# Order of the ScalarE work within one turn of the layer-norm and routing phase (`layer_norms`, `keep`)

A Trainium2 kernel in raw Bass, reviewed for correctness before it was run.

## The reference

~~~python
import numpy as np
import jax
import jax.numpy as jnp
def _softmax(x, axis=-1):
    return jax.nn.softmax(x, axis=axis)
def _gelu(x):
    return jax.nn.gelu(x, approximate=True)
def _silu(x):
    return jax.nn.silu(x)
def _sigmoid(x):
    return jax.nn.sigmoid(x)
def _layernorm(x, axis=-1, eps=1e-05):
    m = jnp.mean(x, axis=axis, keepdims=True)
    v = jnp.var(x, axis=axis, keepdims=True)
    return (x - m) / jnp.sqrt(v + eps)
def _scatter_add(tgt, idx, src, axis=0):
    return tgt.at[idx].add(src)
def _segment_sum(src, seg, n):
    return jax.ops.segment_sum(src, seg, n)
kernel_name = 'mk_sandwich_d1_jaxref_r4_22767d'
def setup_inputs(seed: int=0):
    np.random.seed(seed)
    _w = jnp.asarray
    def _L0_attn_setup():
        import jax, jax.numpy as jnp
        import numpy as np
        B, T, C = (1, 1024, 512)
        H = 16
        D = C // H
        BLOCK = 64
        WINDOW = 256
        DILATION = 64
        GLOBAL_TOKENS = 128
        ROPE_BASE = 10000.0
        SCALE = 1.0 / np.sqrt(D)
        def _rope(x):
            t = jnp.arange(x.shape[2], dtype=jnp.float32)
            inv_freq = 1.0 / ROPE_BASE ** (jnp.arange(0, D, 2, dtype=jnp.float32) / D)
            freqs = jnp.outer(t, inv_freq)
            emb = jnp.concatenate([freqs, freqs], axis=-1)
            cos = jnp.cos(emb)[None, None].astype(x.dtype)
            sin = jnp.sin(emb)[None, None].astype(x.dtype)
            x1, x2 = jnp.split(x, 2, axis=-1)
            rot = jnp.concatenate([-x2, x1], axis=-1)
            return x * cos + rot * sin
        def _token_mask(seq_len):
            nb = (seq_len + BLOCK - 1) // BLOCK
            bp = jnp.arange(nb)
            qb, kb = (bp[:, None], bp[None, :])
            dist = qb - kb
            window_blocks = WINDOW // BLOCK
            window_mask = (dist >= 0) & (dist <= window_blocks)
            global_blocks = max(1, GLOBAL_TOKENS // BLOCK)
            global_mask = kb < global_blocks
            dilation_blocks = max(1, DILATION // BLOCK)
            dilated_mask = kb % dilation_blocks == 0
            causal_mask = kb <= qb
            block_mask = (window_mask | global_mask | dilated_mask) & causal_mask
            tok = jnp.repeat(jnp.repeat(block_mask, BLOCK, axis=0), BLOCK, axis=1)
            return tok[:seq_len, :seq_len]
        key = jax.random.key(seed)
        ks = jax.random.split(key, 5)
        x = jax.random.normal(ks[0], (B, T, C), dtype=jnp.float32)
        w_q = jax.random.normal(ks[1], (C, C), dtype=jnp.float32) * 0.02
        w_k = jax.random.normal(ks[2], (C, C), dtype=jnp.float32) * 0.02
        w_v = jax.random.normal(ks[3], (C, C), dtype=jnp.float32) * 0.02
        w_o = jax.random.normal(ks[4], (C, C), dtype=jnp.float32) * 0.02
        return {'x': x, 'w_q': w_q, 'w_k': w_k, 'w_v': w_v, 'w_o': w_o}
    _L0_attn_in = _L0_attn_setup()
    def _L0_ffn_setup():
        import jax, jax.numpy as jnp
        import numpy as np
        B, S, H = (2, 512, 512)
        E, K, F = (32, 4, 352)
        FS = 1408
        EPS = 1e-06
        CAP = 256
        key = jax.random.key(seed)
        ks = jax.random.split(key, 10)
        s = 0.02
        return {'hidden_states': jax.random.normal(ks[0], (B, S, H), jnp.float32), 'w_norm': 1.0 + 0.02 * jax.random.normal(ks[1], (H,), jnp.float32), 'w_router': s * jax.random.normal(ks[2], (H, E), jnp.float32), 'w_gate': s * jax.random.normal(ks[3], (E, H, F), jnp.float32), 'w_up': s * jax.random.normal(ks[4], (E, H, F), jnp.float32), 'w_down': s * jax.random.normal(ks[5], (E, F, H), jnp.float32), 'sw_gate': s * jax.random.normal(ks[6], (H, FS), jnp.float32), 'sw_up': s * jax.random.normal(ks[7], (H, FS), jnp.float32), 'sw_down': s * jax.random.normal(ks[8], (FS, H), jnp.float32), 'w_shared_gate': s * jax.random.normal(ks[9], (H, 1), jnp.float32)}
    _L0_ffn_in = _L0_ffn_setup()
    _d = {'L0_attn_x': _L0_attn_in['x'], 'L0_attn_w_q': _L0_attn_in['w_q'], 'L0_attn_w_k': _L0_attn_in['w_k'], 'L0_attn_w_v': _L0_attn_in['w_v'], 'L0_attn_w_o': _L0_attn_in['w_o'], 'L0_ffn_w_norm': _L0_ffn_in['w_norm'], 'L0_ffn_w_router': _L0_ffn_in['w_router'], 'L0_ffn_w_gate': _L0_ffn_in['w_gate'], 'L0_ffn_w_up': _L0_ffn_in['w_up'], 'L0_ffn_w_down': _L0_ffn_in['w_down'], 'L0_ffn_sw_gate': _L0_ffn_in['sw_gate'], 'L0_ffn_sw_up': _L0_ffn_in['sw_up'], 'L0_ffn_sw_down': _L0_ffn_in['sw_down'], 'L0_ffn_w_shared_gate': _L0_ffn_in['w_shared_gate']}
    _x0 = _d['L0_attn_x']
    _d['L0_attn_x'] = jax.random.normal(jax.random.fold_in(jax.random.key(seed), 1), (1, 2048, 512), dtype=_x0.dtype)
    del _x0
    return _d
def reference(L0_attn_x, L0_attn_w_q, L0_attn_w_k, L0_attn_w_v, L0_attn_w_o, L0_ffn_w_norm, L0_ffn_w_router, L0_ffn_w_gate, L0_ffn_w_up, L0_ffn_w_down, L0_ffn_sw_gate, L0_ffn_sw_up, L0_ffn_sw_down, L0_ffn_w_shared_gate):
    def _L0_attn_ref(x, w_q, w_k, w_v, w_o):
        import jax, jax.numpy as jnp
        import numpy as np
        B, T, C = (1, 1024, 512)
        H = 16
        D = C // H
        BLOCK = 64
        WINDOW = 256
        DILATION = 64
        GLOBAL_TOKENS = 128
        ROPE_BASE = 10000.0
        SCALE = 1.0 / np.sqrt(D)
        def _rope(x):
            t = jnp.arange(x.shape[2], dtype=jnp.float32)
            inv_freq = 1.0 / ROPE_BASE ** (jnp.arange(0, D, 2, dtype=jnp.float32) / D)
            freqs = jnp.outer(t, inv_freq)
            emb = jnp.concatenate([freqs, freqs], axis=-1)
            cos = jnp.cos(emb)[None, None].astype(x.dtype)
            sin = jnp.sin(emb)[None, None].astype(x.dtype)
            x1, x2 = jnp.split(x, 2, axis=-1)
            rot = jnp.concatenate([-x2, x1], axis=-1)
            return x * cos + rot * sin
        def _token_mask(seq_len):
            nb = (seq_len + BLOCK - 1) // BLOCK
            bp = jnp.arange(nb)
            qb, kb = (bp[:, None], bp[None, :])
            dist = qb - kb
            window_blocks = WINDOW // BLOCK
            window_mask = (dist >= 0) & (dist <= window_blocks)
            global_blocks = max(1, GLOBAL_TOKENS // BLOCK)
            global_mask = kb < global_blocks
            dilation_blocks = max(1, DILATION // BLOCK)
            dilated_mask = kb % dilation_blocks == 0
            causal_mask = kb <= qb
            block_mask = (window_mask | global_mask | dilated_mask) & causal_mask
            tok = jnp.repeat(jnp.repeat(block_mask, BLOCK, axis=0), BLOCK, axis=1)
            return tok[:seq_len, :seq_len]
        Bc, Tc, Cc = x.shape
        q = (x @ w_q.T).reshape(Bc, Tc, H, D).transpose(0, 2, 1, 3)
        k = (x @ w_k.T).reshape(Bc, Tc, H, D).transpose(0, 2, 1, 3)
        v = (x @ w_v.T).reshape(Bc, Tc, H, D).transpose(0, 2, 1, 3)
        q = _rope(q)
        k = _rope(k)
        scores = jnp.einsum('bhqd,bhkd->bhqk', q, k) * SCALE
        tok_mask = _token_mask(Tc)
        scores = jnp.where(tok_mask[None, None], scores, -jnp.inf)
        attn = jax.nn.softmax(scores, axis=-1)
        ctx = jnp.einsum('bhqk,bhkd->bhqd', attn, v)
        ctx = ctx.transpose(0, 2, 1, 3).reshape(Bc, Tc, Cc)
        return ctx @ w_o.T
    def _L0_ffn_ref(hidden_states, w_norm, w_router, w_gate, w_up, w_down, sw_gate, sw_up, sw_down, w_shared_gate):
        import jax, jax.numpy as jnp
        import numpy as np
        B, S, H = (2, 512, 512)
        E, K, F = (32, 4, 352)
        FS = 1408
        EPS = 1e-06
        CAP = 256
        inp = hidden_states
        xf = inp.astype(jnp.float32)
        var = jnp.mean(xf * xf, axis=-1, keepdims=True)
        x = (w_norm * (xf * jax.lax.rsqrt(var + EPS))).astype(inp.dtype)
        Bq, Sq, Hq = x.shape
        x = x.reshape(-1, Hq)
        T = Bq * Sq
        logits = x @ w_router
        probs = jax.nn.softmax(logits.astype(jnp.float32), axis=-1)
        w_topk, sel = jax.lax.top_k(probs, K)
        w_topk = w_topk.astype(x.dtype)
        flat_e = sel.reshape(-1)
        order = jnp.argsort(flat_e)
        sorted_e = flat_e[order]
        counts = jnp.zeros((E,), jnp.int32).at[flat_e].add(1)
        starts = jnp.cumsum(counts) - counts
        pos = jnp.arange(T * K) - starts[sorted_e]
        tok = order // K
        valid = pos < CAP
        dest = jnp.where(valid, pos, CAP)
        buf = jnp.zeros((E, CAP + 1, Hq), x.dtype).at[sorted_e, dest].set(x[tok])
        buf = buf[:, :CAP]
        g = jnp.einsum('ech,ehf->ecf', buf, w_gate)
        u = jnp.einsum('ech,ehf->ecf', buf, w_up)
        y = jnp.einsum('ecf,efh->ech', jax.nn.silu(g) * u, w_down)
        wv = w_topk.reshape(-1)[order] * valid.astype(x.dtype)
        gath = y[sorted_e, jnp.minimum(pos, CAP - 1)]
        out = jnp.zeros((T, Hq), x.dtype).at[tok].add(gath * wv[:, None])
        sh = jax.nn.silu(x @ sw_gate) * (x @ sw_up) @ sw_down
        sh = jax.nn.sigmoid(x @ w_shared_gate) * sh
        out = out + sh
        return inp + out.reshape(Bq, Sq, Hq)
    x = L0_attn_x
    x = x + _layernorm(_L0_attn_ref(_layernorm(x, axis=-1), L0_attn_w_q, L0_attn_w_k, L0_attn_w_v, L0_attn_w_o), axis=-1)
    x = x + _layernorm(_L0_ffn_ref(_layernorm(x, axis=-1), L0_ffn_w_norm, L0_ffn_w_router, L0_ffn_w_gate, L0_ffn_w_up, L0_ffn_w_down, L0_ffn_sw_gate, L0_ffn_sw_up, L0_ffn_sw_down, L0_ffn_w_shared_gate), axis=-1)
    return x
_drawn_inputs = setup_inputs
def setup_inputs(seed=0):
    import zlib
    import numpy as np
    out = dict(_drawn_inputs(seed))
    spreads = {}
    factors = {'L0_ffn_w_norm': 8.0,
     'L0_ffn_w_router': 8.0,
     'L0_ffn_w_gate': 8.0,
     'L0_ffn_w_up': 8.0,
     'L0_ffn_w_down': 8.0,
     'L0_ffn_sw_gate': 3.537,
     'L0_ffn_sw_up': 3.52,
     'L0_ffn_sw_down': 3.51,
     'L0_ffn_w_shared_gate': 8.0}
    for name, (base, spread) in spreads.items():
        noise = np.random.default_rng([zlib.crc32(name.encode()), seed]).standard_normal(out[name].shape)
        drawn = base * np.exp(spread * noise) if base else spread * noise
        out[name] = jnp.asarray(drawn.astype(out[name].dtype))
    for name, factor in factors.items():
        out[name] = (out[name] * factor).astype(out[name].dtype)
    return out
~~~

## The kernel before

This version passed the check below.

Parts that the change does not touch are left out, as marked.

~~~python
from contextlib import ExitStack
import concourse.bass as bass
from concourse import mybir
P = 128
F32 = mybir.dt.float32
F32R = mybir.dt.float32r
BF16 = mybir.dt.bfloat16
I32 = mybir.dt.int32
U32 = mybir.dt.uint32
ALU = mybir.AluOpType
ACT = mybir.ActivationFunctionType
AX = mybir.AxisListType
ds = bass.ds
T, C = 2048, 512
NT, KC = T // P, C // P
H, D = 16, 32
HG = P // D
NG = H // HG
QC = 512
NQ = T // QC
QT = QC // P
HALF = 64
BIG = -1.0e30
LN_EPS, RMS_EPS = 1e-5, 1e-6
E, K, F, CAP = 32, 4, 352, 256
FS = 1408
NFS = FS // P
FT = [(0, 128), (128, 128), (256, 96)]
SLOTS = E * CAP
ST = CAP // P
PRODUCTS = ((0, 0), (0, 1), (1, 0))
# ... lines 32 to 42 left out
class Mem:
    def __init__(self, nc, ctx):
        self.nc, self.ctx = nc, ctx
    def sb(self, name, shape, dt=F32):
        return self.ctx.enter_context(self.nc.sbuf_tensor(name, shape, dt))
    def ps(self, name, shape, dt=F32):
        return self.ctx.enter_context(self.nc.psum_tensor(name, shape, dt))
    def sem(self, name):
        return self.ctx.enter_context(self.nc.semaphore(name))
# ... lines 52 to 56 left out
def norm_and_transpose(nc, x_dram, identity_dram, tables, ident, neg_half, xnT):
    NB = 4
# ... lines 59 to 132 left out
def interleave(pieces, steps, units, ahead, last_added, parts):
    MATMUL, FULL_PRECISION, VECTOR = 0.215 / QC, 0.86 / QC, 0.61 / QC
    TURN, ROWS = 0.3, 5.0
# ... lines 136 to 140 left out
    def unit():
# ... lines 142 to 148 left out
        use += 1
        if not maxima or maxima[0][1] != qc:
            order.append(("negmax", qc))
            dve += 0.8
# ... lines 153 to 170 left out
    for piece in pieces:
        what, qc, *at = piece
        if what == "scores" and at == [0, 0] and qc:
            while qc not in rows_ready:
                if not turn_or_unit(pe):
                    pe += 0.05
            while pe < rows_ready[qc] and maxima:
                if not turn_or_unit(pe):
                    pe += 0.05
        while turn_or_unit(pe + 0):
# ... lines 181 to 184 left out
        else:
            w = QC - steps[qc][at[0]][1]
            pe += MATMUL * w + 0.03 if what == "scores" else FULL_PRECISION * w / parts[qc][at[0]] + 0.12
            if what == "values" and qc == NQ - 1 and at[0] in last_added[1:] and at[1] == 0:
                dve += 2 * VECTOR * w
    assert not maxima and not turns
    return order
def head_columns(w_dram, at):
    return w_dram.rearrange("(k p) n -> p k n", p=P)[:, :, at]
def attention(nc, wq_t, wk_t, wv_t, ctx_dram, ident, xnT, cos, sin, rotate, wq, wk, wv):
# ... lines 195 to 212 left out
    V_AHEAD = 2 * (NT - QT - len(units[0]) // 2)
# ... lines 214 to 228 left out
    HALF_IN = 2 * 3 * HG * 16
    M_ROW = 3 * D
    with ExitStack() as ctx:
# ... lines 232 to 347 left out
        def _(pe):
            with pe.Fori(0, NG) as g:
# ... lines 350 to 372 left out
                def max_unit(qc, n, use):
# ... lines 374 to 376 left out
                    last = pe.matmul(mx[:, use % 2, 0:w], stack[0][j][0:M_ROW, qt * P:(qt + 1) * P],
                                     stack[1][j][0:M_ROW, kc * QC:kc * QC + w], start=True, stop=not diagonal)
                    if diagonal:
                        last = pe.matmul(mx[:, use % 2, w - P:w], first_half[:], second_big[:],
# ... lines 381 to 388 left out
                def scores(qc, i, j):
# ... lines 390 to 396 left out
                    last = pe.matmul(st[:, j, q0:QC], stack[1][j][0:M_ROW + 2, kt * P:(kt + 1) * P],
                                     stack[0][j][0:M_ROW + 2, qc * QC + q0:(qc + 1) * QC],
                                     start=True, stop=not diagonal)
                    if diagonal:
                        last = pe.matmul(st[:, j, q0:q0 + P], second_half[:], first_big[:],
# ... lines 402 to 418 left out
                def sum_probs(qc, i, part):
                    cols = part_of(qc, i, part)
                    s = first_step[qc] + i
                    for j in range(HG):
                        last = pe.matmul(den[j * D:(j + 1) * D, cols], ones[:], probs[s % 2][:, j, cols],
                                         start=(i == 0),
                                         stop=(i == len(steps[qc]) - 1 and not added_steps[qc]))
                    if part == parts[qc][i] - 1:
                        last.then_inc(pv_done, 1)
# ... lines 428 to 509 left out
                                was = s - 2 - first_step[in_chunk]
                                if was in added_steps[in_chunk][1:]:
                                    for by in range(2):
                                        if n_adds[by][in_chunk]:
                                            act.wait_ge(summed[by],
                                                        adds(g, by, in_chunk, added_steps[in_chunk].index(was)))
                            act.activation(probs[s % 2][:, heads, q0:QC], st[:, heads, q0:QC], ACT.Exp,
                                           scale=scale).then_inc(exp_done, 1)
                        if i in added_steps[qc][:1]:
                            if sums_of(qc) == 0:
                                act.wait_ge(split_done, g * n_rope + n_rope)
                            else:
                                act.wait_ge(den_done, g * n_sums + sums_of(qc))
                            act.wait_ge(exp_done, g * (2 * n_steps) + (2 * s + 2))
                            act.copy(sums[:, :, q0:QC], probs[s % 2][:, :, q0:QC]).then_inc(sums_begun, 1)
        @block.vector
        def _(dve):
            dve.memset(tops[:], -3.0e38).then_inc(zeros_set, 1)
            dve.memset(spread[:], 0.0).then_inc(zeros_set, 1)
            dve.wait_ge(zeros_set, 2)
            dve.sem_inc(mx_free, 2)
            for started in (w_in, v_projected, pv_done, ctx_ready, max_rows_in, *stack_in, *ctx_stored):
                dve.sem_inc(started, 1)
            per = 2 * n_rope + 5 * NQ
            with dve.Fori(0, NG) as g:
                c = Chain(dve, chain, g * per)
                for u in range(n_rope):
                    b, (s, tc) = u % 2, rope_units[u]
                    cols = slice(tc * QC, (tc + 1) * QC)
                    dve.wait_ge(rotated, g * n_rope + (u + 1))
                    c.link(dve.tensor_tensor(by_sin[:, b], st[:, b], sin[:, cols], ALU.mult))
                    dve.wait_ge(cos_done, g * n_rope + (u + 1))
                    dve.tensor_tensor(by_sin[:, b], by_sin[:, b], by_cos[:, b], ALU.add).then_inc(added, 1)
                    dve.wait_ge(added, g * n_rope + (u + 1))
                    dve.wait_ge(stack_in[tc // 2], g * HALF_IN + 1)
                    c.link(dve.tensor_copy(hilo[s][:, 0, cols], by_sin[:, b]))
                    dve.tensor_tensor(hilo[s][:, 1, cols], by_sin[:, b], hilo[s][:, 0, cols].bitcast(F32),
                                      ALU.subtract).then_inc(split_done, 1)
                state = {"use": 0}
                def max_of_unit(qc, n):
                    qt, kc, j, w = units[qc][n]
                    dve.wait_ge(mx_ready, g * n_mx + (state["use"] + 1))
                    dve.tensor_reduce(tops[:, qt, j, kc:kc + 1], mx[:, state["use"] % 2, 0:w], AX.X,
                                      ALU.max).then_inc(mx_free, 1)
                    state["use"] += 1
                def negate_and_split(qc):
                    dve.wait_ge(mx_free, g * n_mx + (state["use"] + 2))
                    lo_hi = spread[:].rearrange("p t (j r) -> p t j r", r=D)
                    c.link(dve.tensor_reduce(negmax[:], tops[:, QT * qc:QT * (qc + 1)], AX.X, ALU.max,
                                             negate=True))
                    c.link(dve.tensor_copy(negmax_hi[:], negmax[:]))
                    dve.tensor_copy(lo_hi[:, :, :, 0], negmax_hi[:].bitcast(F32))
                    dve.tensor_tensor(lo_hi[:, :, :, 1], negmax[:], negmax_hi[:].bitcast(F32),
                                      ALU.subtract).then_inc(negmax_split, 1)
                def max_to_rows(qc):
                    dve.wait_ge(mx_ready, g * n_mx + (state["use"] + 1))
                    dve.wait_ge(max_rows_in, g * (64 * NQ) + (64 * qc + 1))
                    dve.tensor_copy(max_rows[:], mx[:, state["use"] % 2]).then_inc(mx_free, 1)
                    dve.wait_ge(mx_free, g * n_mx + (state["use"] + 3))
                    dve.sem_inc(max_rows_set, 1)
                    state["use"] += 1
                def normalise(qc):
                    if added_steps[qc]:
                        dve.wait_ge(den_done, g * n_sums + (sums_of(qc) + 1))
                    else:
                        dve.wait_ge(pv_done, g * n_steps + (first_step[qc] + len(steps[qc]) + 1))
                    c.link(dve.transpose(den_turned[:], den[:]))
                    c.link(dve.reciprocal(rden_one[:], den_turned[:].rearrange("p (b c) -> p b c", c=D)[:, :, 0]))
                    c.link(dve.transpose(rden[:], rden_one[:].rearrange("p (b o) -> p b o", o=1)
                                         .to_broadcast([P, QC // D, D])))
                    dve.wait_ge(ctx_stored[qc % 2], g * (16 * NQ // 2) + (16 * (qc // 2) + 1))
                    dve.tensor_tensor(ctxs[qc % 2][:], pv[:], rden[:], ALU.mult).then_inc(ctx_ready, 1)
                for n in range(len(units[0])):
                    max_of_unit(0, n)
                negate_and_split(0)
                max_to_rows(0)
                for n in range(V_AHEAD):
                    max_of_unit(1, n)
                for what, qc, *at in order:
                    if what == "unit":
                        max_of_unit(qc, *at)
                    elif what == "negmax":
                        negate_and_split(qc)
                    elif what == "turn":
                        max_to_rows(qc)
                    elif what == "values" and at[1] == 0 and n_adds[1][qc] and at[0] in added_steps[qc][1:]:
                        add_to_sums(dve, g, qc, added_steps[qc].index(at[0]) - 1, 1)
                    elif what == "normalise":
                        normalise(qc)
                c.done(per)
def layer_norms(nc, x_dram, ctx_dram, wo_t, w_norm_row, w_router, w_shared_gate, tokens_dram,
                ident, neg_half, x1, acc, xfT, logits):
    NB = 4
    TURNS = NT // NB
    with ExitStack() as ctx:
        m = Mem(nc, ctx)
        ct, xt = m.sb("c_ctx", [P, NB, NG, P]), m.sb("c_x", [P, NB, C])
        wo = m.sb("c_wo", [P, KC, C])
        w_norm = m.sb("c_w_norm", [P, C])
        wr = m.sb("c_w_router", [P, KC, E + 1])
        sq = m.sb("c_sq", [P, 2, C])
        x1s = xf = m.sb("c_x1s_xf", [P, NB, C])
        o_centred = h = m.sb("c_o_centred_h", [P, NB, C])
        xft = m.sb("c_xft", [P, NB, KC, P])
        stats, mv = m.sb("c_stats", [P, NB, 6]), m.sb("c_mv", [P, NB, 2])
        negmean = m.sb("c_negmean", [P, NB])
        veps, rstd = m.sb("c_veps", [P, NB]), m.sb("c_rstd", [P, NB])
        mean_sq = m.sb("c_mean_sq", [P, NB])
        held = m.sem("c_held")
        ob, tp, lg = m.ps("c_o", [P, NB, C]), m.ps("c_tp", [P, 2, KC, P]), m.ps("c_lg", [P, 2, 512])
        wo_in, w_in = m.sem("c_wo_in"), m.sem("c_w_in")
        in_ready = [m.sem(f"c_in_ready{b}") for b in range(NB)]
        o_ready = m.sem("c_o_ready")
        negmean_done = m.sem("c_negmean_done")
        o_centred_done = m.sem("c_o_centred_done")
        x1_done = m.sem("c_x1_done")
        x1_kept = m.sem("c_x1_kept")
        h_done, sq_done = m.sem("c_h_done"), m.sem("c_sq_done")
        stats_done, mv_done = m.sem("c_stats_done"), m.sem("c_mv_done")
        var_ready, rstd_ready = m.sem("c_var_ready"), m.sem("c_rstd_ready")
        xf_done = m.sem("c_xf_done")
        xf_stored = [m.sem(f"c_xf_stored{b}") for b in range(NB)]
        turned = m.sem("c_turned")
        turn_copied = m.sem("c_turn_copied")
        xft_kept = m.sem("c_xft_kept")
        lg_ready = m.sem("c_lg_ready")
        lg_copied = m.sem("c_lg_copied")
        block = ctx.enter_context(nc.Block())
        wr_dram = w_router.rearrange("(k p) e -> p k e", p=P)
        @block.sync
        def _(sp):
            with sp.Fori(0, TURNS) as i:
                row = [sp.snap(i * (NB * P) + b * P) for b in range(NB)]
                for b in range(NB):
                    sp.wait_ge(o_ready, i * NB + (b + 1))
                    sp.wait_ge(x1_done, i * NB + (b + 1))
                    sp.dma_start(ct[:, b], ctx_dram.rearrange("(g p) t -> p g t", p=P)[:, :, ds(row[b], P)])\
                        .then_inc(in_ready[b], 16)
                    sp.dma_start(xt[:, b], x_dram[ds(row[b], P), :]).then_inc(in_ready[b], 16)
        @block.tensor
        def _(pe):
            pe.sem_inc(o_ready, NB)
            pe.sem_inc(turned, NB)
            pe.sem_inc(lg_ready, NB)
            pe.wait_ge(wo_in, 16)
            def project(i):
                for b in range(NB):
                    pe.wait_ge(in_ready[b], i * 32 + 32)
                    pe.wait_ge(o_centred_done, i * NB + (b + 1))
                    for k in range(KC):
                        last = pe.matmul(ob[:, b], ct[:, b, k], wo[:, k], start=(k == 0), stop=(k == KC - 1))
                    last.then_inc(o_ready, 1)
            def turn_and_route(i):
                pe.wait_ge(w_in, 48)
                for b in range(NB):
                    pe.wait_ge(xf_done, i * NB + (b + 1))
                    pe.wait_ge(turn_copied, i * NB + (b + 1))
                    for k in range(KC):
                        last = pe.transpose(tp[:, b % 2, k], xf[:, b, k * P:(k + 1) * P], ident[:])
                    last.then_inc(turned, 1)
                for b in range(NB):
                    pe.wait_ge(turn_copied, i * NB + (b + 3))
                    pe.wait_ge(lg_copied, i * NB + (b + 1))
                    for k in range(KC):
                        last = pe.matmul(lg[:, b % 2, 0:E + 1], xft[:, b, k], wr[:, k],
                                         start=(k == 0), stop=(k == KC - 1))
                    last.then_inc(lg_ready, 1)
            project(0)
            with pe.Fori(0, TURNS - 1) as i:
                project(i + 1)
                turn_and_route(i)
            turn_and_route(TURNS - 1)
        @block.scalar
        def _(act):
            act.dma_start(wo[:], wo_t.rearrange("(k p) n -> p k n", p=P)).then_inc(wo_in, 16)
            act.dma_start(w_norm[:], w_norm_row.to_broadcast([P, C])).then_inc(w_in, 16)
            act.dma_start(wr[:, :, 0:E], wr_dram).then_inc(w_in, 16)
            act.dma_start(wr[:, :, E:E + 1], w_shared_gate.rearrange("(k p) e -> p k e", p=P),
                          allow_slow_non_contiguous=True).then_inc(w_in, 16)
            act.sem_inc(turn_copied, 2)
            act.sem_inc(lg_copied, 2)
            act.sem_inc(o_centred_done, NB)
            def centre(i):
                for b in range(NB):
                    act.wait_ge(negmean_done, i * NB + (b + 1))
                    act.wait_ge(x1_done, i * NB + (b + 1))
                    act.activation(o_centred[:, b], ob[:, b], ACT.Identity, bias=negmean[:, b:b + 1])\
                        .then_inc(o_centred_done, 1)
            def keep(i, row, last=False):
                for b in range(NB):
                    act.wait_ge(x1_done, i * NB + (b + 1 + NB))
                    hold(act, held)
                    act.copy(x1[:, ds(i * (NB * C) + b * C, C)], x1s[:, b]).then_inc(x1_kept, 1)
                for b in range(NB):
                    act.wait_ge(h_done, i * NB + (b + 1))
                    hold(act, held)
                    act.copy(acc[:, ds(i * (NB * C) + b * C, C)], h[:, b])
                for b in range(NB):
                    act.wait_ge(xf_done, i * NB + (b + 1))
                    act.dma_start(tokens_dram[ds(row[b], P), :], xf[:, b]).then_inc(xf_stored[b], 16)
                for b in range(NB):
                    act.wait_ge(turned, i * NB + (b + 1 + NB))
                    act.wait_ge(lg_ready, i * NB + (b + 1))
                    act.wait_ge(xft_kept, i * NB + (b + 1))
                    act.copy(xft[:, b], tp[:, b % 2])
                    act.copy(xfT[:, 0, :, ds(i * (NB * P) + b * P, P)], tp[:, b % 2]).then_inc(turn_copied, 1)
                if not last:
                    centre(i + 1)
                for b in range(NB):
                    act.wait_ge(lg_ready, i * NB + (b + 1 + NB))
                    act.copy(logits[:, ds(i * (NB * (E + 1)) + b * (E + 1), E + 1)],
                             lg[:, b % 2, 0:E + 1]).then_inc(lg_copied, 1)
            centre(0)
            with act.Fori(0, TURNS - 1) as i:
                keep(i, [act.snap(i * (NB * P) + b * P) for b in range(NB)])
            keep(TURNS - 1, [(NT - NB + b) * P for b in range(NB)], last=True)
            for b in range(NB):
                act.wait_ge(xf_stored[b], 16 * TURNS + 1)
        @block.gpsimd
        def _(pool):
            pool.sem_inc(xft_kept, NB)
            def deviation(i, phase, b):
                n = phase * NB + b
                pool.wait_ge(var_ready, i * (3 * NB) + (n + 1))
                pool.tensor_tensor(rstd[:, b:b + 1], veps[:, b:b + 1], neg_half[:], ALU.pow)\
                    .then_inc(rstd_ready, 1)
            def keep_lo(i, b):
                at = ds(i * (NB * P) + b * P, P)
                pool.wait_ge(turn_copied, i * NB + (b + 3))
                hold(pool, held)
                pool.tensor_tensor(xfT[:, 1, :, at], xft[:, b], xfT[:, 0, :, at], ALU.subtract).then_inc(xft_kept, 1)
            for phase in range(3):
                for b in range(NB):
                    deviation(0, phase, b)
            with pool.Fori(0, TURNS - 1) as i:
                for b in range(NB):
                    deviation(i + 1, 0, b)
                for b in range(NB):
                    deviation(i + 1, 1, b)
                    keep_lo(i, b)
                for b in range(NB):
                    deviation(i + 1, 2, b)
            for b in range(NB):
                keep_lo(TURNS - 1, b)
        @block.vector
        def _(dve):
            dve.sem_inc(x1_done, NB)
            for b in range(NB):
                dve.sem_inc(xf_stored[b], 1)
            dve.wait_ge(w_in, 48)
            with dve.Fori(0, TURNS) as i:
                def stats_of(ready, src):
                    def step(b):
                        dve.wait_ge(ready, i * NB + (b + 1 + NB))
                        dve.bn_stats(stats[:, b], src[:, b]).then_inc(stats_done, 1)
                    return step
                def mean_var(phase):
                    def step(b):
                        dve.wait_ge(stats_done, i * (2 * NB) + (phase * NB + b + 1))
                        hold(dve, held)
                        dve.bn_aggr(mv[:, b], stats[:, b]).then_inc(mv_done, 1)
                    return step
                def var_eps(phase):
                    def step(b):
                        dve.wait_ge(mv_done, i * (2 * NB) + (phase * NB + b + 1))
                        dve.tensor_scalar(veps[:, b:b + 1], mv[:, b, 1:2], LN_EPS, None,
                                          ALU.add).then_inc(var_ready, 1)
                        if phase == 0:
                            dve.tensor_scalar(negmean[:, b:b + 1], mv[:, b, 0:1], -1.0, None,
                                              ALU.mult).then_inc(negmean_done, 1)
                    return step
                def residual(b):
                    dve.wait_ge(rstd_ready, i * (3 * NB) + (b + 1))
                    dve.wait_ge(o_centred_done, i * NB + (b + 1 + NB))
                    dve.wait_ge(in_ready[b], i * 32 + 32)
                    dve.wait_ge(turned, i * NB + (b + 1))
                    dve.wait_ge(xf_stored[b], i * 16 + 1)
                    dve.scalar_tensor_tensor(out=x1s[:, b], in0=o_centred[:, b], scalar=rstd[:, b:b + 1],
                                             in1=xt[:, b], op0=ALU.mult, op1=ALU.add).then_inc(x1_done, 1)
                def normal(b):
                    dve.wait_ge(rstd_ready, i * (3 * NB) + (b + 1 + NB))
                    dve.tensor_scalar(h[:, b], x1s[:, b], mv[:, b, 0:1], rstd[:, b:b + 1],
                                      ALU.subtract, ALU.mult).then_inc(h_done, 1)
                def square_sum(b):
                    dve.wait_ge(h_done, i * NB + (b + 1))
                    dve.tensor_tensor_reduce(sq[:, b % 2], h[:, b], h[:, b], 1.0 / C, 0.0, ALU.mult, ALU.add,
                                             mean_sq[:, b:b + 1]).then_inc(sq_done, 1)
                def rms_eps(b):
                    dve.wait_ge(sq_done, i * NB + (b + 1))
                    dve.tensor_scalar(veps[:, b:b + 1], mean_sq[:, b:b + 1], RMS_EPS, None,
                                      ALU.add).then_inc(var_ready, 1)
                staggered(NB, stats_of(o_ready, ob), mean_var(0), var_eps(0))
                staggered(NB, residual, stats_of(x1_done, x1s), mean_var(1), var_eps(1))
                staggered(NB, normal, square_sum, rms_eps)
                for b in range(NB):
                    dve.wait_ge(rstd_ready, i * (3 * NB) + (b + 1 + 2 * NB))
                    dve.wait_ge(x1_kept, i * NB + (b + 1))
                    dve.scalar_tensor_tensor(out=xf[:, b], in0=h[:, b], scalar=rstd[:, b:b + 1], in1=w_norm[:],
                                             op0=ALU.mult, op1=ALU.mult).then_inc(xf_done, 1)
def gate_and_up_products(pe, xfT, chunk, weights, banks):
    for w, bank in zip(weights, banks):
        for k in range(KC):
            for part, (of_w, of_x) in enumerate(PRODUCTS):
                last = pe.matmul(bank, w[:, of_w, k], xfT[:, of_x, k, chunk * QC:(chunk + 1) * QC],
                                 start=(k == 0 and part == 0), stop=(k == KC - 1 and part == 2))
    return last
def route(nc, before_dram, logits, best, slots, shared_gate, loads, splits, xfT, first_split, first_banks):
    with ExitStack() as ctx:
        m = Mem(nc, ctx)
        probs = m.sb("r_probs", [P, NT, E])
        rowmax, rowsum = m.sb("r_rowmax", [P, NT]), m.sb("r_rowsum", [P, NT])
        gate_e = m.sb("r_gate_e", [P, NT])
        top, top_at = m.sb("r_top", [P, NT, 8]), m.sb("r_top_at", [P, NT, 8], U32)
        expert = m.sb("r_expert", [P, NT, K])
        lane, lane_i = m.sb("r_lane", [P, NT, E]), m.sb("r_lane_i", [P, NT, E], I32)
        spare, spare_i = m.sb("r_spare", [P, 1]), m.sb("r_spare_i", [P, 1], I32)
        chosen = [m.sb(f"r_chosen{k}", [P, NT, E]) for k in range(K)]
        mask, mask_b = m.sb("r_mask", [P, NT, E]), m.sb("r_mask_b", [P, NT, E], BF16)
        before, before_b = m.sb("r_before", [P, P]), m.sb("r_before_b", [P, P], BF16)
        ones_b = m.sb("r_ones", [P, P], BF16)
        tile_sum, prefix = m.sb("r_tile_sum", [P, NT, E]), m.sb("r_prefix", [P, NT + 1, E])
        at = m.sb("r_at", [P, NT, E])
        picked = m.sb("r_picked", [P, NT, E])
        place, fits = m.sb("r_place", [P, NT, K]), m.sb("r_fits", [P, NT, K])
        slot, tile_of = m.sb("r_slot", [P, NT, K]), m.sb("r_tile_of", [P, NT, K])
        within_ps, sum_ps = m.ps("r_within", [P, NT * E]), m.ps("r_sum", [P, NT * E])
        before_in, lanes_set = m.sem("r_before_in"), m.sem("r_lanes_set")
        shifted, exp_done = m.sem("r_shifted"), m.sem("r_exp_done")
        mask_ready, counted, chain = m.sem("r_mask_ready"), m.sem("r_counted"), m.sem("r_chain")
        loaded, weights_hi, weights_split = m.sem("r_loaded"), m.sem("r_weights_hi"), m.sem("r_weights_split")
        block = ctx.enter_context(nc.Block())
        lg = logits[:].rearrange("p (t e) -> p t e", t=NT)
        @block.sync
        def _(sp):
            sp.dma_start(before[:], before_dram).then_inc(before_in, 16)
            for place, array in loads:
                sp.dma_start(place, array).then_inc(loaded, 16)
        @block.gpsimd
        def _(pool):
            pool.iota(lane_i[:], pattern=[[0, NT], [1, E]], base=0, channel_multiplier=0).then_inc(lanes_set, 1)
            pool.wait_ge(lanes_set, 1)
            pool.iota(spare_i[:], pattern=[[0, 1]], base=SLOTS, channel_multiplier=1).then_inc(lanes_set, 1)
            for n, (raw, hi, lo) in enumerate(splits):
                pool.wait_ge(weights_hi, n + 1)
                pool.tensor_tensor(lo, raw, hi, ALU.subtract).then_inc(weights_split, 1)
        @block.scalar
        def _(act):
            act.wait_ge(shifted, 1)
            act.activation(probs[:], probs[:], ACT.Exp).then_inc(exp_done, 1)
            act.activation(gate_e[:], lg[:, :, E], ACT.Exp, scale=-1.0).then_inc(exp_done, 1)
            act.wait_ge(loaded, 16 * len(loads))
            for raw, hi, lo in splits:
                act.copy(hi, raw).then_inc(weights_hi, 1)
        @block.tensor
        def _(pe):
            pe.wait_ge(mask_ready, 1)
            flat = mask_b[:].rearrange("p t e -> p (t e)")
            pe.matmul(within_ps[:], before_b[:], flat, start=True, stop=True)
            pe.matmul(sum_ps[:], ones_b[:], flat, start=True, stop=True).then_inc(counted, 1)
            pe.wait_ge(weights_split, len(splits))
            gate_and_up_products(pe, xfT, 0, first_split, first_banks)
        @block.vector
        def _(dve):
            c = Chain(dve, chain)
            def over_experts(a):
                return a[:].rearrange("p (t o) -> p t o", o=1).to_broadcast([P, NT, E])
            c.link(dve.tensor_reduce(rowmax[:], lg[:, :, 0:E], AX.X, ALU.max))
            dve.tensor_tensor(probs[:], lg[:, :, 0:E], over_experts(rowmax), ALU.subtract).then_inc(shifted, 1)
            dve.wait_ge(lanes_set, 2)
            dve.wait_ge(before_in, 16)
            dve.tensor_copy(lane[:], lane_i[:])
            dve.tensor_copy(spare[:], spare_i[:])
            dve.tensor_copy(before_b[:], before[:])
            dve.memset(ones_b[:], 1.0)
            dve.wait_ge(exp_done, 2)
            c.link(dve.tensor_reduce(rowsum[:], probs[:], AX.X, ALU.add))
            c.link(dve.reciprocal(rowsum[:], rowsum[:]))
            c.link(dve.tensor_tensor(probs[:], probs[:], over_experts(rowsum), ALU.mult))
            c.link(dve.tensor_scalar(gate_e[:], gate_e[:], 1.0, None, ALU.add))
            dve.reciprocal(shared_gate[:], gate_e[:])
            for t in range(NT):
                last = dve.max(top[:, t], probs[:, t])
            c.link(last)
            for t in range(NT):
                last = dve.max_index(top_at[:, t], top[:, t], probs[:, t])
            c.link(last)
            c.link(dve.tensor_copy(expert[:], top_at[:, :, 0:K]))
            for k in range(K):
                last = dve.tensor_tensor(chosen[k][:], lane[:],
                                         expert[:, :, k:k + 1].to_broadcast([P, NT, E]), ALU.is_equal)
            c.link(last)
            c.link(dve.tensor_tensor(mask[:], chosen[0][:], chosen[1][:], ALU.add))
            c.link(dve.tensor_tensor(mask[:], mask[:], chosen[2][:], ALU.add))
            dve.tensor_tensor(mask_b[:], mask[:], chosen[3][:], ALU.add).then_inc(mask_ready, 1)
            c.link(dve.memset(prefix[:, 0], 0.0))
            dve.wait_ge(counted, 1)
            c.link(dve.tensor_copy(tile_sum[:], sum_ps[:].rearrange("p (t e) -> p t e", t=NT)))
            for t in range(NT):
                c.link(dve.tensor_tensor(prefix[:, t + 1], prefix[:, t], tile_sum[:, t], ALU.add))
            c.link(dve.tensor_tensor(at[:], within_ps[:].rearrange("p (t e) -> p t e", t=NT),
                                     prefix[:, 0:NT], ALU.add))
            for k in range(K):
                c.link(dve.tensor_tensor(picked[:], chosen[k][:], at[:], ALU.mult))
                c.link(dve.tensor_reduce(place[:, :, k], picked[:], AX.X, ALU.add))
            c.link(dve.tensor_scalar(fits[:], place[:], float(CAP), None, ALU.is_lt))
            c.link(dve.tensor_scalar(tile_of[:], place[:], float(P), float(1 - P * E * ST), ALU.is_ge, ALU.mult))
            c.link(dve.scalar_tensor_tensor(out=slot[:], in0=place[:], scalar=float(E * ST), in1=tile_of[:],
                                            op0=ALU.mult, op1=ALU.add))
# ... lines 918 to 926 left out
def shared_expert(nc, sw_gate, sw_up, sw_down, raw, first_split, gp, up, ids_dram, y_dram, xfT, slots, shared_gate, acc, tables,
                  tokens_dram, ids, ids_first, xg_first):
    with ExitStack() as ctx:
# ... lines 930 to 952 left out
        LAST = NFS - 1
# ... lines 954 to 1008 left out
        def _(pe):
# ... lines 1010 to 1022 left out
            def tile(f, b, last=False):
                for c in range(NQ):
                    if c < NQ - 1:
                        gate_and_up(f, b, c + 1)
                    elif not last:
                        gate_and_up(f + 1, 1 - b, 0)
                    down(f, b, c)
# ... lines 1030 to 1055 left out
        def _(dve):
# ... lines 1057 to 1081 left out
            def tile(f, b, last=False):
                for c in range(NQ):
# ... lines 1084 to 1089 left out
                    accumulate(f, c, range(QT // 2, QT))
                    if c == 1 and not last:
                        split_weights(1 - b, f + 1)
            hidden_full(0, 0)
# ... lines 1094 to 1098 left out
def experts(nc, w_gate, w_up, w_down, tokens_dram, y_dram, ident, ids, first):
    NF = len(FT)
    KH = KC // 2
    with ExitStack() as ctx:
# ... lines 1103 to 1131 left out
        N_HI = 2 + 2 + NF
# ... lines 1133 to 1190 left out
        def _(pe):
            def turn(b, i, in_place=False):
                if not in_place:
                    pe.wait_ge(xg_in[b], i * (16 * ST) + (16 * ST if b else 0))
                for t in range(ST):
# ... lines 1196 to 1233 left out
        def _(act):
# ... lines 1235 to 1239 left out
            def split_hi(parts, loaded, count):
                if count is not None:
                    act.wait_ge(loaded, count)
                for raw, hi, _ in parts:
# ... lines 1244 to 1268 left out
            def expert(b, i, y_row, last=False):
                e = i * 2 + b
                if not last:
                    split_gate(1 - b, i + b)
                hidden(e, 0)
                if not last:
                    split_up(1 - b, i + b)
                hidden(e, 1)
                if not last:
                    split_down(1 - b, i + b)
                hidden(e, 2)
                if not last:
                    tokens_hi(e + 1)
                results(b, e, i, y_row)
# ... lines 1283 to 1324 left out
def combine(nc, y_dram, out_dram, x1, acc, best, slots, neg_half):
    NB, PAIRS = 4, NT // 2
    with ExitStack() as ctx:
# ... lines 1328 to 1382 left out
        def _(dve):
# ... lines 1384 to 1386 left out
            PER_PAIR = 2 * K + 4
# ... lines 1388 to 1453 left out
def sandwich(nc, a, out):
    x_rows = a["x"]
    ctx_dram = nc.dram_tensor("ctx_scratch", [C, T], F32).ap()
    tokens_dram = nc.dram_tensor("tokens_scratch", [T, C], F32).ap()
    ids_dram = nc.dram_tensor("ids_scratch", [SLOTS + P, 1], I32).ap()
    y_dram = nc.dram_tensor("y_scratch", [SLOTS + P, C], F32).ap()
# ... lines 1460 to 1504 left out
def shape_constants():
# ... lines 1506 to 1515 left out
    return {
        "identity": np.eye(P, dtype=f32),
        "rope_cos": np.ascontiguousarray(np.tile(np.cos(angles), (HG, 1))),
        "rope_sin": np.ascontiguousarray(np.tile(np.sin(angles), (HG, 1))),
# ... lines 1520 to 1522 left out
def kernel(**inputs):
# ... lines 1524 to 1544 left out
    handles = {n: nc.dram_tensor(f"in_{n}", v.shape, mybir.dt.from_np(v.dtype), kind="ExternalInput").ap()
               for n, v in arrays.items()}
    out = nc.dram_tensor("out", (T, C), F32, kind="ExternalOutput").ap()
# ... lines 1548 to 1551 left out
~~~

## The change

The change lets ScalarE centre the next turn's attention projection as soon as this turn's normalised tokens are finished and queued for storage. The copies of the transposed tokens out of PSUM then follow. VectorE can begin the next turn's residual earlier, while TensorE is still transposing the current turn. The amount of work and all semaphore thresholds stay as they were.

~~~diff
--- before.py
+++ after.py
@@ -706,16 +706,16 @@
                     act.copy(acc[:, ds(i * (NB * C) + b * C, C)], h[:, b])
                 for b in range(NB):
                     act.wait_ge(xf_done, i * NB + (b + 1))
                     act.dma_start(tokens_dram[ds(row[b], P), :], xf[:, b]).then_inc(xf_stored[b], 16)
+                if not last:
+                    centre(i + 1)
                 for b in range(NB):
                     act.wait_ge(turned, i * NB + (b + 1 + NB))
                     act.wait_ge(lg_ready, i * NB + (b + 1))
                     act.wait_ge(xft_kept, i * NB + (b + 1))
                     act.copy(xft[:, b], tp[:, b % 2])
                     act.copy(xfT[:, 0, :, ds(i * (NB * P) + b * P, P)], tp[:, b % 2]).then_inc(turn_copied, 1)
-                if not last:
-                    centre(i + 1)
                 for b in range(NB):
                     act.wait_ge(lg_ready, i * NB + (b + 1 + NB))
                     act.copy(logits[:, ds(i * (NB * (E + 1)) + b * (E + 1), E + 1)],
                              lg[:, b % 2, 0:E + 1]).then_inc(lg_copied, 1)
~~~

## The check

The check is the build for the chip, then a run in the instruction-level simulator with its race detector on. The run must end, and the outputs must be finite and agree with the reference within bounds. The ways it can end:

A. it passes
B. a data race: two accesses to the same memory (SBUF, PSUM or DRAM) that nothing orders, a PSUM bank conflict among them
C. a semaphore race: a wait that different increments can meet, or an increment or clear that is not ordered with a wait and can change what the wait sees
D. deadlock or hang: instructions wait on each other for ever, whether the build finds the cycle, the simulator stops, or the run times out
E. NaN or inf turns up in an output or on the way
F. wrong values: finite, but they differ from the reference by more than the check allows
G. a read of memory that was never written or still holds another tile's data, or an access out of bounds
H. the build refuses the kernel: no space, an operand or instruction that the hardware rules do not allow, or a check of the builder such as low-precision accumulation
I. the chip stops the program with an error

## The review, before the run

The change moves `centre(i + 1)` ahead of the `tp` copies in `keep`. NB = 4 and TURNS = 4, so the loop runs i = 0, 1, 2 and centres turns 1, 2 and 3. `keep(3, last=True)` skips it.

**Aliased buffer `o_centred = h`.** This is the main risk: `centre(i+1)` overwrites `h` of turn i.
- VectorE reads `h` last in the `xf` step. ScalarE has already passed `act.wait_ge(xf_done, i * NB + (b + 1))` for all four b in the store loop, which still precedes the moved call.
- `square_sum` runs before that step, through `sq_done`, `var_ready` and `rstd_ready`.
- ScalarE's own reader is `act.copy(acc[...], h[:, b])`. It comes earlier in the same queue, but has no `then_inc`.
- In the old order, the wait for `turned(i,2)` implied `turn_copied(i,0)` and therefore a completed acc copy. That indirect proof is gone.
- What remains is a write after a read on one in-order engine, four engine instructions apart. The Trainium skill's PSUM page calls the ScalarE queue strict FIFO, so the read comes first. This place deserves the least trust, because it depends on how the detector treats one engine's program order.

**Deadlock.** ScalarE now needs `negmean_done(i+1, 0..3)` before it frees `tp`.
- `negmean` comes from VectorE's first `staggered` group of turn i+1, which needs only `o_ready(i+1,b)` and the end of VectorE's turn i.
- TensorE issues `project(i + 1)` before `turn_and_route(i)`. It needs `o_centred_done >= (i+1)*4+b+1`; with the initial 4, that is `centre(i,b)`.
- It also needs loads that SP issues after `project(i,b)` and `residual(i,b)`. None of these waits for the tp copies of turn i.
- VectorE's turn i ends on `x1_kept`, which is incremented earlier in `keep(i)`, and on phase-2 `rstd_ready`. The latter sits behind `keep_lo(i-1)` and thus the copies of turn i-1, which ScalarE finished before `keep(i)`.
- `turn(i,2)` needs `turn_copied >= 4i+3`; with the initial 2, that is copy (i,0). ScalarE reaches it after the centre.
- `residual(i+1,2)` waits for `turned(i,2)`, but every `negmean` of that turn is issued earlier. No cycle closes.
- GpSimd runs `deviation(i+1,0,*)` before any `keep_lo(i)`, so phase-0 `rstd` does not depend on the moved copies.

**Earlier residual.** `o_centred_done(i+1)` no longer implies the tp copies of turn i. `residual` writes `x1s`, which is `xf`, and has its own guards.
- `turned, i * NB + (b + 1)` taken at turn i+1 is `turn(i,b)`, given the initial 4.
- `xf_stored[b], i * 16 + 1` at turn i+1 means that the store of turn i has landed.
- `x1_kept` came before `xf`. All readers are covered.

**`ob` and its banks.** Each `ob[:, b]` is 512 fp32, one bank. `negmean_done(b)` follows `bn_stats` of that bank, so ScalarE and VectorE do not meet there. `project(i+2,b)` waits for `centre(i+1,b)`. `tp` and `lg` take two banks each, making eight in all. Centring beside transposes touches different banks.

**Small tiles.** `negmean[b]` is rewritten only after VectorE has waited for `o_centred_done` of the previous turn. `veps` and `rstd` keep their handshake through `var_ready` and `rstd_ready`.

**`xft`, `xfT`, `logits`.** The waits on `turned`, `lg_ready` and `xft_kept` are unchanged. `xft_kept >= 4i+b+1` means `keep_lo(i-1,b)`, which finished before phase 2 of turn i. `route(i,2)` still needs logits copy (i,0), which follows the tp copies and needs only `route(i,0)`.

**Counts.** `o_centred_done` rises by 4 initially plus 4 per turn, `turn_copied` by 2 plus 4 per turn. Each gets the same number of increments from the same engine, in the same order, so no wait gains a second way to be met.

**Numerics and build.** Operands, dtypes, shapes and allocation are untouched. The same instructions are emitted in another order.

Chances: A 0.77, B 0.12, C 0.02, D 0.05, E 0.005, F 0.02, G 0.005, H 0.005, I 0.005.

Forecast: A.

## The result

The version failed with a data race.

~~~text
RaceCondition: Single-core race (core 0)
WRITE(c_o_centred_h) without proper synchronization with prior op READ(c_o_centred_h) which is Activation instruction #406, but this WRITE is only synchronized with Activation instructions through #405.
Prior Instruction I-4588 : ACT TensorCopy out=[dt.float32@acc_set:R[Activation_tmp_4589][[8192, 128], [1, 512]]] in=[dt.float32@c_o_centred_h_set:[[2048, 128], [1, 512]]] 
Current Instruction I-4652 : ACT Activation wait:S[c_x1_done]>=R[Activation_tmp_4648] out=[dt.float32@c_o_centred_h_set:[[2048, 128], [1, 512]]] in=[dt.float32@c_o_set:[[2048, 128], [1, 512]], dt.float32@c_negmean_set:[[4, 128], [1, 1]], 1, 0] func=ActivationFunctionType.Identity  update:S[c_o_centred_done]++1
~~~

## The repair

A later version passed the same check. Against the failing version:

~~~diff
--- before.py
+++ after.py
@@ -618,18 +618,19 @@
         held = m.sem("c_held")
         ob, tp, lg = m.ps("c_o", [P, NB, C]), m.ps("c_tp", [P, 2, KC, P]), m.ps("c_lg", [P, 2, 512])
         wo_in, w_in = m.sem("c_wo_in"), m.sem("c_w_in")
         in_ready = [m.sem(f"c_in_ready{b}") for b in range(NB)]
         o_ready = m.sem("c_o_ready")
         negmean_done = m.sem("c_negmean_done")
         o_centred_done = m.sem("c_o_centred_done")
         x1_done = m.sem("c_x1_done")
         x1_kept = m.sem("c_x1_kept")
+        h_kept = m.sem("c_h_kept")
         h_done, sq_done = m.sem("c_h_done"), m.sem("c_sq_done")
         stats_done, mv_done = m.sem("c_stats_done"), m.sem("c_mv_done")
         var_ready, rstd_ready = m.sem("c_var_ready"), m.sem("c_rstd_ready")
         xf_done = m.sem("c_xf_done")
         xf_stored = [m.sem(f"c_xf_stored{b}") for b in range(NB)]
         turned = m.sem("c_turned")
         turn_copied = m.sem("c_turn_copied")
         xft_kept = m.sem("c_xft_kept")
         lg_ready = m.sem("c_lg_ready")
@@ -683,33 +684,35 @@
         def _(act):
             act.dma_start(wo[:], wo_t.rearrange("(k p) n -> p k n", p=P)).then_inc(wo_in, 16)
             act.dma_start(w_norm[:], w_norm_row.to_broadcast([P, C])).then_inc(w_in, 16)
             act.dma_start(wr[:, :, 0:E], wr_dram).then_inc(w_in, 16)
             act.dma_start(wr[:, :, E:E + 1], w_shared_gate.rearrange("(k p) e -> p k e", p=P),
                           allow_slow_non_contiguous=True).then_inc(w_in, 16)
             act.sem_inc(turn_copied, 2)
             act.sem_inc(lg_copied, 2)
             act.sem_inc(o_centred_done, NB)
+            act.sem_inc(h_kept, NB)
             def centre(i):
                 for b in range(NB):
                     act.wait_ge(negmean_done, i * NB + (b + 1))
                     act.wait_ge(x1_done, i * NB + (b + 1))
+                    act.wait_ge(h_kept, i * NB + (b + 1))
                     act.activation(o_centred[:, b], ob[:, b], ACT.Identity, bias=negmean[:, b:b + 1])\
                         .then_inc(o_centred_done, 1)
             def keep(i, row, last=False):
                 for b in range(NB):
                     act.wait_ge(x1_done, i * NB + (b + 1 + NB))
                     hold(act, held)
                     act.copy(x1[:, ds(i * (NB * C) + b * C, C)], x1s[:, b]).then_inc(x1_kept, 1)
                 for b in range(NB):
                     act.wait_ge(h_done, i * NB + (b + 1))
                     hold(act, held)
-                    act.copy(acc[:, ds(i * (NB * C) + b * C, C)], h[:, b])
+                    act.copy(acc[:, ds(i * (NB * C) + b * C, C)], h[:, b]).then_inc(h_kept, 1)
                 for b in range(NB):
                     act.wait_ge(xf_done, i * NB + (b + 1))
                     act.dma_start(tokens_dram[ds(row[b], P), :], xf[:, b]).then_inc(xf_stored[b], 16)
                 if not last:
                     centre(i + 1)
                 for b in range(NB):
                     act.wait_ge(turned, i * NB + (b + 1 + NB))
                     act.wait_ge(lg_ready, i * NB + (b + 1))
                     act.wait_ge(xft_kept, i * NB + (b + 1))
~~~

## Which parts matter

Each of these was run through the same check:

- only the part of the repair at lines 627 to 627 (from `h_done, sq_done = m.sem("c_h_done"), m.sem("c_sq_done")`) of the failing version: failed with a data race, as before
- the repair without its part at lines 692 to 692 (from `def centre(i):`) of the failing version: deadlocked ("DeadlockException: Deadlock detected! / simulate(): machine quiescent with 14 timeline(s) still parked — deadlock: /   core 0 I-4524: parked on SemWait { wait: SyncWait { sync_type: semaphore, id: 157, ant_name: Some("c_h_kept"), wait_mode: sem_ge_imm, wait_value: Some(1), wait_reg: None }, receive_overhead_ns: 8 }")
- the repair without its part at lines 696 to 696 (from `act.activation(o_centred[:, b], ob[:, b], ACT.Identity, bias=negmean[:`) of the failing version: failed with a data race, as before
- the repair without its part at lines 706 to 706 (from `act.copy(acc[:, ds(i * (NB * C) + b * C, C)], h[:, b])`) of the failing version: deadlocked ("DeadlockException: Deadlock detected! / simulate(): machine quiescent with 15 timeline(s) still parked — deadlock: /   core 0 I-4421: parked on DeviceAcquire { device: Engine { engine: PE, component: WAIT_STAGE }, role: OTHER, parts: DeviceParts { mask: 65535, mode: 0 } }")

## Why

**The fault.** `o_centred = h = m.sb("c_o_centred_h", [P, NB, C])` is one buffer under two names. In `keep(i)` ScalarE reads it with `act.copy(acc[:, ds(i * (NB * C) + b * C, C)], h[:, b])`, which increments no semaphore. `centre(i + 1)`, also on ScalarE, then overwrites it with `act.activation(o_centred[:, b], ob[:, b], ...)`. The message names this pair: an ACT TensorCopy into `acc` and an ACT Activation writing `c_o_centred_h`. Both carry registers (`Activation_tmp_4589`, `Activation_tmp_4648`), so both belong to the loop body.

**Why the old order passed.** The tp copies stood between the two.
- ScalarE waited for `turned, i * NB + (b + 1 + NB)`. At b = 2 that is 4i+7, and with the initial 4 it means turn (i,2).
- TensorE had issued turn (i,2) only after `turn_copied >= 4i+3`. With the initial 2, that is copy (i,0).
- Copy (i,0) follows all four acc copies in ScalarE's queue. The message speaks of "instructions through #405", so the detector appears to count an engine's completions as a prefix. Knowing copy (i,0) done therefore covered the acc copies.

This round trip through TensorE was the only proof that the reads had finished.

**What remains after the move.** The waits ahead of `centre(i + 1)` give less.
- `xf_done` of turn i, b = 3, was incremented after VectorE's `x1_kept, i * NB + (b + 1)`. It covers ScalarE through the x1 copy (i,3).
- `x1_done, (i+1)*4+b+1`, less the initial 4, is only the residual of turn i.
- `negmean_done` of turn i+1 rests on `o_ready(i+1)`. `project(i + 1)` stands before `turn_and_route(i)` in TensorE's code. It waits for `o_centred_done` of turn i and for `in_ready` of turn i+1, whose loads SP issues after `o_ready` and `x1_done` of turn i.

Nothing printed covers an acc copy of turn i. If the reported pair is b = 0, #405 is the x1 copy (i,3) and #406 the first acc copy, which fits the printed numbers. The message prints no offset that confirms b, and the body of `hold` is left out, so this reading is not settled. The run shows that `hold` did not order this pair.

**The repair.** It makes the direct edge.
- `.then_inc(h_kept, 1)` on the acc copy signals that the read is complete.
- `act.wait_ge(h_kept, i * NB + (b + 1))` in `centre` consumes it. In `centre(i + 1)` the threshold is 4i+b+5; less the initial 4 that is acc copy (i,b), the exact reader.
- `act.sem_inc(h_kept, NB)` lets `centre(0)` through, which has no earlier copy to wait for.

This is a cure rather than silence: the write now waits for completion of the read, and the earlier centring is kept.

**What the part runs decide.**
- The declaration alone still races.
- Without the wait the race returns.
- Without `sem_inc`, the run deadlocks on `c_h_kept` with `wait_value: Some(1)`. That fits `centre(0)`, b = 0, which stands before every acc copy.
- Without the increment the run deadlocks too. The printed line shows only a parked PE entry. By count, `centre(1)` needs 5 and `h_kept` stays at 4.

So wait, increment and initial value belong together, and no line of the repair is unrelated. Putting `centre(i + 1)` back behind the tp copies would give the version that passed, without the overlap.

## On a chip

No run on a chip is shown. The Trainium skill's VectorE page measures a same-engine read after write going stale with no semaphore between two consecutive instructions, but it measures no ScalarE write after a read. Here three other ScalarE engine instructions and several waits lie between, so harm looks unlikely, yet nothing shown rules it out.

## The review in hindsight

The review found the buffer, the reader without `then_inc` and the lost chain through `turned(i,2)` and `turn_copied(i,0)`. It called this the place of least trust, and still forecast A with B at 0.12.

The step that went wrong: "What remains is a write after a read on one in-order engine, four engine instructions apart. The Trainium skill's PSUM page calls the ScalarE queue strict FIFO, so the read comes first." It took the order in which instructions start for proof that an earlier one has finished, and, though it had named the doubt, forecast that the detector would accept it.

The printed code spoke against that. Engines here wait on their own semaphores: ScalarE waits for `exp_done` before `act.copy(sums[:, :, q0:QC], ...)`, and VectorE waits for `h_done` before squaring `h` and for `x1_done` before the statistics of `x1s`. Those waits would be pointless if program order were enough. They guard reads after writes, so they did not prove the rule for a write after a read, but the suspicion had no closing line of code and should have weighed more.

The deadlock analysis and the semaphore counts agree with the result. The repaired version keeps the new order and passes.

## What to carry to other kernels

When work moves earlier on one engine, list every wait it used to stand behind and ask which completed accesses those waits proved, including accesses by the same engine. A shared buffer whose reader increments nothing may be safe only through such an indirect chain. In this raw kernel, program order on one engine did not satisfy the race detector even for a write after a read. Give the reader its own increment, make the later write wait for it, and count the initial value so that the first trip can pass and each later trip waits for the right read.
